# Conditioned token mixing, grouped-query attention, state-space convolution and low-rank gated feed-forward

A Trainium2 kernel in raw Bass, and a series of changes to it. Each change is traced through the code, then its result is given.

The kernel runs three phases, `weights_and_ssm`, `attention` and `ssm_and_ffn`, each a block in which every engine has its own instruction stream and semaphores alone order the streams. The first phase loads weights on the sync queue, gathers the conditioning rows `wg` with a one-hot matmul into `pg`, folds `wdk` with `wupk` and `wupv` in four blocks `m` of three matmul groups over six PSUM banks, and builds the state-space kernel on the vector, scalar and tensor engines. Each folded block passes through one of two `wkv` slots, chosen by `m % 2`: the scalar engine writes most columns, the vector engine writes the rotary columns from `wkr`, and the sync queue stores the slot to DRAM. `unfolded` and `roped` order each store after its writers, and `wkv_out` orders the reuse of a slot after its store. The attention phase then loops over quarters of the tokens with weights split into high and low parts, and the last phase applies the convolution and the gated feed-forward.

## The inputs

The reference program's inputs, by name, type and shape:

~~~text
x: float32 [128, 32, 512]
itok_B_0_15: int32 [128]
itok_B_78_3631: int32 [128]
L0_cond_weights: float32 [16, 32, 32]
L0_attn_Wq: float32 [4096, 512]
L0_attn_Wkr: float32 [512, 512]
L0_attn_Wdk: float32 [512, 512]
L0_attn_Wupk: float32 [512, 512]
L0_attn_Wupv: float32 [1024, 512]
L0_attn_Wo: float32 [512, 4096]
L0_cond2_log_dt: float32 [32]
L0_cond2_C: float32 [32, 64, 2]
L0_cond2_log_A_real: float32 [32, 64]
L0_cond2_A_imag: float32 [32, 64]
L0_cond2_D: float32 [32]
L0_ffn_W: float32 [512, 512]
L0_ffn_b: float32 [512]
L0_ffn_A: float32 [512, 32]
L0_ffn_Bmat: float32 [32, 512]
L0_ffn_LiMEs: float32 [8, 32]
~~~

## The kernel

This version passes the check below. Parts that the changes do not touch are left out, as marked.

~~~python
from contextlib import ExitStack
import math
import numpy as np
import concourse.bass as bass
from concourse import mybir
F32 = mybir.dt.float32
F32R = mybir.dt.float32r
I32 = mybir.dt.int32
ALU = mybir.AluOpType
ACT = mybir.ActivationFunctionType
AX = mybir.AxisListType
P = 128
BATCH, SEQ, DM = 128, 32, 512
TOK = BATCH * SEQ
KB = DM // P
KVH, GRP, HD = 8, 4, 128
CH = 512
BCH = CH // SEQ
QTOK = 1024
NQ = TOK // QTOK
UPQ = KVH * (QTOK // CH)
TPC = CH // P
NST, NSTATE = 16, 64
NE, RANK = 8, 32
NC_, NF_ = 16, 32
NSEC = 5
SECW = [NC_, NC_, NF_, 1, 1]
SECO = [0, NC_, 2 * NC_, 2 * NC_ + NF_, 2 * NC_ + NF_ + 1]
NANG = 2 * NC_ + NF_ + 2
KPAD = P - 1 + DM + 1
SCALE = 1.0 / math.sqrt(HD)
TWO_PI = 2.0 * math.pi
PI_HEAD = 6.28125
PI_MID = float(np.float32(np.round((TWO_PI - PI_HEAD) * 2 ** 22) / 2 ** 22))
PI_TAIL = TWO_PI - PI_HEAD - PI_MID
LN2_HEAD = float(np.float32(np.round(math.log(2.0) * 2 ** 12) / 2 ** 12))
LN2_TAIL = math.log(2.0) - LN2_HEAD
MAGIC = float(1.5 * 2 ** 23)
C_ROPE = 0
C_MASK = C_ROPE + 4 * SEQ
C_ID = C_MASK + SEQ
C_PIDX = C_ID + P
C_LAG = C_PIDX + KB
C_PHASE = C_LAG + NANG
C_W = C_PHASE + 2 * NSEC
def constants():
    c = np.zeros((P, C_W), np.float32)
    inv = 1.0 / 10000.0 ** (np.arange(0, HD, 2, dtype=np.float32) / HD)
    freqs = np.outer(np.arange(SEQ, dtype=np.float32), inv)
    emb = np.concatenate([freqs, freqs], -1)
    cos, sin = np.cos(emb).T, np.sin(emb).T
    sin = np.concatenate([-sin[:64], sin[64:]], 0)
    roped = (np.arange(HD) % 64 < 32)[:, None]
    c[:, 0:SEQ], c[:, SEQ:2 * SEQ] = cos, sin
    c[:, 2 * SEQ:3 * SEQ], c[:, 3 * SEQ:4 * SEQ] = np.where(roped, cos, 1.0), np.where(roped, sin, 0.0)
    pos = np.arange(P) % SEQ
    c[:, C_MASK:C_MASK + SEQ] = np.where(np.arange(SEQ)[None] <= pos[:, None], 0.0, -1e9)
# ... lines 58 to 67 left out
NCH = TOK // CH
HQ = GRP * CH
class Shared:
    pass
def shared(nc, ctx):
    def sb(name, shape, dt=F32):
        return ctx.enter_context(nc.sbuf_tensor(name, shape, dt))
    def sem(name):
        return ctx.enter_context(nc.semaphore(name))
# ... lines 77 to 99 left out
def load_tokens(sp, io, sh, q):
    for i in range(2):
        sp.dma_start(sh.xt[:, 4 * i:4 * i + 4, :],
                     io["x_tok"][bass.ds(q * QTOK + i * 512, 512), :].rearrange("(t p) f -> p t f", p=P))\
          .then_inc(sh.x_in, 16)
def load_cond(sp, scratch, sh, q):
    for b in range(4):
        sp.dma_start(sh.bdc[32 * b:32 * b + 32, :, 32 * b:32 * b + 32],
                     scratch["wg"].rearrange("(t b) (c d) -> b c t d", b=4, c=SEQ)
                     [b, :, bass.ds(q * (QTOK // P), QTOK // P), :]).then_inc(sh.bdc_in, 16)
def load_queries(sp, io, sh, kind, place, head):
    src = io["wqT"].rearrange("(k p) (m n) -> p k m n", p=P, n=GRP * HD)[
        :, 2 * kind:2 * kind + 2, bass.ds(head, 1), :]
    sp.dma_start(sh.stage[:, place % 2, :, :].unsqueeze(2), src).then_inc(sh.stage_in[place % 2], 16)
def load_toeplitz(sp, scratch, sh, dst, s, i):
    base = scratch["kpad"][bass.ds(s, 1), 0:DM]
    src = bass.AP(tensor=base.tensor, offset=base.offset, ap=[[1, P], [1, DM]])
    sp.dma_start(dst, src).then_inc(sh.toep_in[i], 16)
def weights_and_ssm(nc, io, scratch, sh):
    with ExitStack() as ctx:
        def sb(name, shape, dt=F32):
            return ctx.enter_context(nc.sbuf_tensor(name, shape, dt))
        def sem(name):
            return ctx.enter_context(nc.semaphore(name))
        cst = sh.cst
        wdk = sb("a_wdk", [P, KB, DM])
        wupk = sb("a_wupk", [P, KB, DM])
        wupv = sb("a_wupv", [P, KB, KVH * HD])
        wkr = sb("a_wkr", [P, KB, DM])
        wkv = sb("a_wkv", [P, 2, KVH, 2 * HD])
        condi = sb("a_condi", [NST, BATCH], I32)
        condf = sb("a_condf", [NST, BATCH])
        onehot = sb("a_onehot", [NST, BATCH])
        wcond = sb("a_wcond", [NST, SEQ * SEQ])
        wg = sb("a_wg", [P, SEQ * SEQ])
        par = sb("a_par", [P, 5, SEQ])
        dskip = sb("a_dskip", [1, SEQ])
        eab = sb("a_eab", [P, 2, SEQ])
        ek = sb("a_ek", [P, 2, SEQ])
        er_ = sb("a_er", [P, 2, SEQ])
        ei_ = sb("a_ei", [P, 2, SEQ], I32)
        xy = sb("a_xy", [P, 2, SEQ])
        tnh = sb("a_tnh", [P, SEQ])
        mag = sb("a_mag", [P, SEQ, NC_ + NF_])
        ang = sb("a_ang", [P, SEQ, NANG])
        turn = sb("a_turn", [P, SEQ, NANG])
        sn = sb("a_sn", [P, SEQ, NANG])
        tmp = sb("a_tmp", [P, 16, SEQ])
        lft = sb("a_lft", [P, SEQ, NC_])
        lf2 = sb("a_lf2", [P, SEQ, NC_])
        rgt = sb("a_rgt", [P, SEQ, NF_])
        kern, zrow = sh.kern, sh.zrow
        pe = [ctx.enter_context(nc.psum_tensor(f"a_pe{i}", [P, 512], F32)) for i in range(6)]
        pg = ctx.enter_context(nc.psum_tensor("a_pg", [P, 2, 512], F32))
        cst_in, ssm_in, cond_in = sh.cst_in, sem("a_ssm_in"), sem("a_cond_in")
        wdk_in, wupk_in, wupv_in, wkr_in = (sem(f"a_{x}_in") for x in ("wdk", "wupk", "wupv", "wkr"))
        hot = sem("a_hot")
        gathered = sem("a_gathered")
        wg_ready = sem("a_wg_ready")
        folded = sem("a_folded")
        unfolded = sem("a_unfolded")
        roped = sem("a_roped")
        xy_ready, mag_ready = sem("a_xy_ready"), sem("a_mag_ready")
        mags, ang_ready, sines = sem("a_mags"), sem("a_ang_ready"), sem("a_sines")
        factors = sem("a_factors")
        kernel_mm = sem("a_kernel_mm")
        kern_ready = sem("a_kern_ready")
        zeroed = sem("a_zeroed")
        chain = sem("a_chain")
        wg_out = sem("a_wg_out")
        wkv_out = [sem("a_wkv_out0"), sem("a_wkv_out1")]
        block = ctx.enter_context(nc.Block())
        @block.sync
        def _(sp):
            sp.dma_start(cst[:], io["consts"]).then_inc(cst_in, 16)
            sp.dma_start(condi[:], io["cond"].partition_broadcast(NST)).then_inc(cond_in, 16)
            for n, name in ((0, "log_A_real"), (2, "A_imag"), (3, "C_re"), (4, "C_im")):
                for half in range(2):
                    sp.dma_start(par[half * NSTATE:(half + 1) * NSTATE, n, :], io[name]).then_inc(ssm_in, 16)
            sp.dma_start(par[:, 1, :], io["log_dt"].partition_broadcast(P)).then_inc(ssm_in, 16)
            sp.dma_start(dskip[:], io["D"].rearrange("(a h) -> a h", a=1)).then_inc(ssm_in, 16)
            sp.dma_start(wcond[:], io["w_cond"]).then_inc(cond_in, 16)
            sp.dma_start(wdk[:], io["wdk"].rearrange("(c p) n -> p c n", p=P)).then_inc(wdk_in, 16)
            sp.dma_start(wupk[:], io["wupkT"].rearrange("(c p) n -> p c n", p=P)).then_inc(wupk_in, 16)
            sp.dma_start(wupv[:], io["wupvT"].rearrange("(c p) n -> p c n", p=P)).then_inc(wupv_in, 16)
            sp.dma_start(wkr[:], io["wkrT"].rearrange("(c p) n -> p c n", p=P)).then_inc(wkr_in, 16)
            sp.wait_ge(wg_ready, 2)
            sp.dma_start(scratch["wg"], wg[:]).then_inc(wg_out, 16)
            load_tokens(sp, io, sh, 0)
            for kind in range(2):
                sp.wait_ge(sh.w_lo_done, 2 * kind + 1)
                load_queries(sp, io, sh, kind, kind, 0)
            sp.wait_ge(wg_out, 16)
            load_cond(sp, scratch, sh, 0)
            sp.dma_start(sh.lens_i[:], io["length"].partition_broadcast(P)).then_inc(sh.len_in, 16)
            for m in range(KB):
                sp.wait_ge(unfolded, 3 * (m + 1))
                sp.wait_ge(roped, m + 1)
                sp.dma_start(scratch["wkv"][m], wkv[:, m % 2, :, :]).then_inc(wkv_out[m % 2], 16)
            sp.wait_ge(zeroed, 1)
            sp.dma_start(scratch["kpad"][:, 0:P - 1], zrow[:, 0:P - 1]).then_inc(sh.kpad_out, 16)
            sp.wait_ge(kern_ready, 3)
            sp.dma_start(scratch["kpad"][:, P - 1:P - 1 + DM].rearrange("h (a c) -> a h c", c=NF_),
                         kern).then_inc(sh.kpad_out, 16)
            sp.wait_ge(wkv_out[0], 32)
            sp.wait_ge(wkv_out[1], 32)
        @block.gpsimd
        def _(pool):
            pool.memset(sh.stage[:, 0, 0, 0:1], 0.0).then_inc(sh.w_lo_done, 1)
            pool.memset(sh.bdc[:], 0.0).then_inc(sh.w_lo_done, 1)
            pool.memset(sh.stage[:, 1, 0, 0:1], 0.0).then_inc(sh.w_lo_done, 1)
            pool.memset(zrow, 0.0).then_inc(zeroed, 1)
        @block.scalar
        def _(act):
            for j in range(2):
                act.wait_ge(gathered, j + 1)
                act.activation(wg[:, j * 512:(j + 1) * 512], pg[:, j, :], ACT.Copy).then_inc(wg_ready, 1)
            act.wait_ge(xy_ready, 1)
            act.activation(tnh[:], xy[:, 0, :], ACT.Tanh, scale=0.5).then_inc(mags, 1)
            act.wait_ge(mag_ready, 1)
            act.activation(mag[:], mag[:], ACT.Exp).then_inc(mags, 1)
            for m in range(KB):
                if m == 2:
                    act.wait_ge(ang_ready, 1)
                    act.activation(sn[:], ang[:], ACT.Sin).then_inc(sines, 1)
                if m >= 2:
                    act.wait_ge(wkv_out[m % 2], 16)
                act.wait_ge(folded, 3 * m + 1)
                act.activation(wkv[:, m % 2, :, 0:HD].rearrange("p h (a r) -> p h a r", a=2)[:, :, :, 32:64],
                               pe[m % 2 * 3][:].rearrange("p (h a r) -> p h a r", h=KVH, a=2), ACT.Copy).then_inc(unfolded, 1)
                for j in range(2):
                    act.wait_ge(folded, 3 * m + 2 + j)
                    act.activation(wkv[:, m % 2, 4 * j:4 * j + 4, HD:2 * HD],
                                   pe[m % 2 * 3 + 1 + j][:].rearrange("p (h d) -> p h d", h=4), ACT.Copy).then_inc(unfolded, 1)
        @block.tensor
        def _(t):
            t.wait_ge(hot, 1)
            for j in range(2):
                t.matmul(pg[:, j, :], onehot[:], wcond[:, j * 512:(j + 1) * 512],
                         start=True, stop=True).then_inc(gathered, 1)
            t.wait_ge(wdk_in, 16)
            t.wait_ge(wupk_in, 16)
            for m in range(KB):
                for j in range(3):
                    if m == 0 and j == 1:
                        t.wait_ge(wupv_in, 16)
                    if m >= 2:
                        t.wait_ge(unfolded, 3 * (m - 2) + j + 1)
                    for c in range(KB):
                        w = wupk[:, c, :] if j == 0 else wupv[:, c, (j - 1) * 512:j * 512]
                        mm = t.matmul(pe[m % 2 * 3 + j][:], wdk[:, c, m * P:(m + 1) * P], w, start=c == 0, stop=c == KB - 1)
                    mm.then_inc(folded, 1)
            t.wait_ge(factors, 2)
            t.wait_ge(wg_ready, 2)
            for h in range(SEQ):
                mm = t.matmul(pg[0:NC_, h // 16, (h % 16) * NF_:(h % 16 + 1) * NF_], lft[:, h, :], rgt[:, h, :],
                              start=True, stop=True)
            mm.then_inc(kernel_mm, 1)
        @block.vector
        def _(v):
            done = [0]
            def then(ins):
                done[0] += 1
                ins.then_inc(chain, 1)
                v.wait_ge(chain, done[0])
            def mul(out, a, b):
                then(v.tensor_tensor(out, a, b, ALU.mult))
            def add(out, a, b, op=ALU.add):
                then(v.tensor_tensor(out, a, b, op))
            v.wait_ge(cond_in, 32)
            v.wait_ge(cst_in, 16)
            then(v.tensor_copy(condf[:], condi[:]))
            v.tensor_scalar(onehot[:], condf[:], cst[0:NST, C_PIDX:C_PIDX + 1], None, ALU.is_equal).then_inc(hot, 1)
            ea, dt = eab[:, 0, :], eab[:, 1, :]
            x, y = xy[:, 0, :], xy[:, 1, :]
            v.wait_ge(ssm_in, 160)
            logs = par[:, 0:2, :]
            then(v.tensor_scalar(ek[:], logs, 1.0 / math.log(2.0), MAGIC, ALU.mult, ALU.add))
            then(v.tensor_scalar(ek[:], ek[:], -MAGIC, -126.0, ALU.add, ALU.max))
            then(v.tensor_scalar(ek[:], ek[:], 127.0, None, ALU.min))
            then(v.scalar_tensor_tensor(er_[:], ek[:], -LN2_HEAD, logs, ALU.mult, ALU.add))
            then(v.scalar_tensor_tensor(er_[:], ek[:], -LN2_TAIL, er_[:], ALU.mult, ALU.add))
            then(v.tensor_scalar(ek[:], ek[:], 127.0, None, ALU.add))
            then(v.tensor_copy(ei_[:], ek[:]))
            then(v.tensor_scalar(ei_[:], ei_[:], 23, None, ALU.logical_shift_left))
            then(v.tensor_scalar(eab[:], er_[:], 1.0 / math.factorial(8), None, ALU.mult))
            for order in range(7, 0, -1):
                then(v.scalar_tensor_tensor(eab[:], eab[:], 1.0 / math.factorial(order), er_[:], ALU.add, ALU.mult))
# ... lines 288 to 296 left out
                cst[:, C_LAG:C_LAG + NANG].unsqueeze(1).to_broadcast([P, SEQ, NANG]))
            for s in range(NSEC):
                a, b = SECO[s], SECO[s] + SECW[s]
                then(v.tensor_scalar(turn[:, :, a:b], ang[:, :, a:b], 1.0 / TWO_PI,
                                     cst[:, C_PHASE + s:C_PHASE + s + 1], ALU.mult, ALU.add))
            then(v.tensor_scalar(turn[:], turn[:], MAGIC, None, ALU.add))
            then(v.tensor_scalar(turn[:], turn[:], -MAGIC, None, ALU.add))
            for part in (PI_HEAD, PI_MID, PI_TAIL):
                then(v.scalar_tensor_tensor(ang[:], turn[:], -part, ang[:], ALU.mult, ALU.add))
            for s in range(NSEC):
                a, b = SECO[s], SECO[s] + SECW[s]
                then(v.tensor_scalar(ang[:, :, a:b], ang[:, :, a:b],
                                     cst[:, C_PHASE + NSEC + s:C_PHASE + NSEC + s + 1], None, ALU.add))
            then(v.tensor_scalar(turn[:], ang[:], 1.0 / TWO_PI, MAGIC, ALU.mult, ALU.add))
            then(v.tensor_scalar(turn[:], turn[:], -MAGIC, None, ALU.add))
            then(v.scalar_tensor_tensor(ang[:], turn[:], -TWO_PI, ang[:], ALU.mult, ALU.add))
            then(v.tensor_scalar(ang[:], ang[:], 3.1415925, None, ALU.min))
            v.tensor_scalar(ang[:], ang[:], -3.1415925, None, ALU.max).then_inc(ang_ready, 1)
            v.wait_ge(wkr_in, 16)
            for m in range(KB):
                if m >= 2:
                    v.wait_ge(wkv_out[m % 2], 16)
                v.tensor_copy(wkv[:, m % 2, :, 0:HD].rearrange("p h (a r) -> p h a r", a=2)[:, :, :, 0:32],
                              wkr[:, m, :].rearrange("p (h a r) -> p h a r", h=KVH, a=2)).then_inc(roped, 1)
            em, e0, s2, er, ei, ar2, inv, mr, mi, cr, ci, t0, t1 = [tmp[:, i, :] for i in range(13)]
            v.wait_ge(mags, 2)
            then(v.tensor_scalar(e0, tnh[:], -1.0, 1.0, ALU.mult, ALU.add))
            then(v.reciprocal(em, e0))
            then(v.scalar_tensor_tensor(em, em, 2.0, tnh[:], ALU.mult, ALU.mult))
            v.wait_ge(sines, 1)
            sh, chf = sn[:, :, SECO[3]], sn[:, :, SECO[4]]
            mul(s2, sh, sh)
            then(v.tensor_scalar(s2, s2, 2.0, None, ALU.mult))
            then(v.tensor_scalar(t0, s2, -1.0, 1.0, ALU.mult, ALU.add))
            mul(er, em, t0)
            add(er, er, s2, ALU.subtract)
            mul(t1, sh, chf)
            then(v.tensor_scalar(e0, em, 1.0, 2.0, ALU.add, ALU.mult))
            mul(ei, e0, t1)
            ai = par[:, 2, :]
            mul(ar2, ea, ea)
            mul(t0, ai, ai)
# ... lines 339 to 363 left out
            for j in range(2):
                v.tensor_copy(kern[:, 16 * j:16 * j + 16, :], pg[0:NC_, j, :].rearrange("p (h c) -> p h c", h=16))\
                 .then_inc(kern_ready, 1)
            v.wait_ge(kern_ready, 2)
            v.tensor_tensor(kern[0:1, :, 0], kern[0:1, :, 0], dskip[:], ALU.add).then_inc(kern_ready, 1)
def attention(nc, io, scratch, sh):
    with ExitStack() as ctx:
        def sb(name, shape, dt=F32):
            return ctx.enter_context(nc.sbuf_tensor(name, shape, dt))
        def sem(name):
            return ctx.enter_context(nc.semaphore(name))
# ... lines 375 to 377 left out
        h_hi, h_lo = sb("h_hi", [P, KB, QTOK], F32R), sb("h_lo", [P, KB, QTOK], F32R)
        wq_hi, wq_lo = (sb(f"wq_{x}", [P, 2, KB, GRP * HD], F32R) for x in ("hi", "lo"))
        wkv_hi, wkv_lo = (sb(f"wkv_{x}", [P, 2, KB, 2 * HD], F32R) for x in ("hi", "lo"))
        wo_hi, wo_lo = (sb(f"wo_{x}", [P, GRP, DM], F32R) for x in ("hi", "lo"))
        v_hi, v_lo = (sb(f"v_{x}", [P, TPC, HD], F32R) for x in ("hi", "lo"))
        pr = sb("b_pr", [P, GRP * TPC, SEQ])
        red = sb("b_red", [P, 2, GRP * TPC])
# ... lines 385 to 387 left out
        proj = [ctx.enter_context(nc.psum_tensor(f"proj{i}", [P, 512], F32)) for i in range(3)]
        ps = ctx.enter_context(nc.psum_tensor("scores", [P, 512], F32))
        ob = [ctx.enter_context(nc.psum_tensor(f"outs{i}", [P, 512], F32)) for i in range(4)]
# ... lines 391 to 416 left out
        ROPED = (Q0, Q1, Q2, KEYS, Q3)
        ropes = {"q": (cst[:, C_ROPE:C_ROPE + SEQ], cst[:, C_ROPE + SEQ:C_ROPE + 2 * SEQ]),
                 "k": (cst[:, C_ROPE + 2 * SEQ:C_ROPE + 3 * SEQ], cst[:, C_ROPE + 3 * SEQ:C_ROPE + 4 * SEQ])}
        def head(i):
            return 3 if i == Q3 else i
        def target(i):
            return kT[:] if i == KEYS else qT[:, head(i), :]
        def by_position(ap):
            return ap.rearrange("p (b s) -> p b s", s=SEQ)
        def table(i, which):
            return ropes["k" if i == KEYS else "q"][which].unsqueeze(1).to_broadcast([P, BCH, SEQ])
        QA, QB, OA, OB, KV = range(5)
        FIRST_PIECES = ((0, QA, 0), (1, QB, 0), (2, KV, 0))
        def pieces(w, kinds, last=False):
            if last:
                return [(5 * w + 3 + kind - OA, kind, w) for kind in kinds if kind in (OA, OB)]
            return [(5 * w + 3 + kind, kind, 1 - w) for kind in kinds]
        def half(kind, part, w, j):
            if kind == KV:
                return (wkv_hi, wkv_lo)[part][:, w, 2 * j:2 * j + 2, :].rearrange("p k n -> p (k n)")
            if kind in (OA, OB):
                return (wo_hi, wo_lo)[part][:, 2 * (kind - OA) + j, :]
            return (wq_hi, wq_lo)[part][:, w, 2 * kind + j, :]
        def prev(n):
            return not isinstance(n, int) or n > 0
        def early(u, last):
            return pieces(u // 2 % 2, (OA, OB), last) if u % 2 else []
        def late(u, last):
            return pieces(u // 2 % 2, (KV,) if u % 2 else (QA, QB), last)
        def schedule(eng, mix, step, finish):
            def middle(q, last):
                with eng.Fori(0, 3) as j:
                    for u in range(1, 5):
                        step(u, q * UPQ + j * 4 + u, q * 4 + j + u // 4, q, False)
                for u in range(13, 16):
                    step(u, q * UPQ + u, q * 4 + 3, q, last and u >= 14)
            mix(0)
            step(0, 0, 0, 0, False)
            with eng.Fori(0, NQ - 1) as q:
                middle(q, False)
                step(0, q * UPQ + UPQ, q * 4 + 4, q + 1, False)
            middle(NQ - 1, True)
            finish(NQ * UPQ)
        def mixes(u, last):
            return u == UPQ - 1 and not last
        MIX_TILES = ((0, 1, 2), (3, 4, 5), (6, 7), ())
        @block.sync
        def _(sp):
            def load_sums(c, start):
                sp.dma_start(acc[:, c, :, :],
                             io["xT"].rearrange("(o p) t -> p o t", p=P)[:, :, bass.ds(start, CH)])\
                  .then_inc(acc_in[c], 16)
            def store_sums(q, c):
                sp.wait_ge(acc_done, q * (4 * UPQ) + 4 * (UPQ + c))
                sp.wait_ge(cst_in, 16)
                sp.dma_start(scratch["x2T"][bass.ds(q * 2 + c, 1)].rearrange("a p o t -> (a p) o t"),
                             acc[:, c, :, :]).then_inc(acc_out[c], 16)
            def load_piece(pair, place, kind, own, following):
                sp.wait_ge(w_lo_done, pair * 20 + (2 * place + 1))
                sp.wait_ge(cst_in, 16)
                if kind in (QA, QB):
                    load_queries(sp, io, sh, kind, place, following)
                    return
                dst = stage[:, place % 2, :, :]
                if kind == KV:
                    src = scratch["wkv"].rearrange("k p h n -> p k h n")[:, :, bass.ds(following, 1), :]
                    dst = dst.rearrange("p a (k n) -> p (a k) n", k=2).unsqueeze(2)
                else:
                    g = 2 * (kind - OA)
                    src = io["woT"].rearrange("(h g p) o -> p h g o", p=P, g=GRP)[:, bass.ds(own, 1), g:g + 2, :]
                    dst = dst.unsqueeze(1)
                sp.dma_start(dst, src).then_inc(stage_in[place % 2], 16)
            def load_pair(pair, in_quarter, after, last, q=None):
                for w in range(2):
                    own = in_quarter * 2 + w
                    following = after if w else in_quarter * 2 + 1
                    if q is not None and w == 0:
                        store_sums(q, 0)
                    final = last and w == 1
                    for place, kind, _ in pieces(w, (QA, QB), final):
                        load_piece(pair, place, kind, own, following)
                    if q is not None and w == 0:
                        next_sums(q, 0)
                        store_sums(q, 1)
# ... lines 501 to 503 left out
            def next_sums(q, c):
                sp.wait_ge(acc_out[c], q * 16 + 16)
                sp.wait_ge(cst_in, 16)
                load_sums(c, q * QTOK + (QTOK + c * CH))
# ... lines 508 to 520 left out
            with sp.Fori(1, 3) as p:
                load_pair((NQ - 1) * 4 + p, p, p * 2 + 2, False)
            load_pair(NQ * 4 - 1, 3, 0, True)
            def load_x2(c):
                sp.dma_start(sh.x2[:, c, :, :], scratch["x2T"][c]).then_inc(sh.x2_in, 16)
# ... lines 526 to 530 left out
            for i in range(2):
                load_toeplitz(sp, scratch, sh, bdc[:, 4 * i:4 * i + 4, :].rearrange("p t c -> p (t c)"), i, i)
            sp.wait_ge(w_lo_done, 3 + 6 + 10 * NQ * KVH - 6)
            load_x2(2)
            sp.wait_ge(scores_done, NQ * UPQ)
# ... lines 536 to 539 left out
        @block.gpsimd
        def _(pool):
            pool.memset(diag_hi[:].bitcast(F32), 0.0).then_inc(cleared, 1)
            pool.memset(diag_lo[:].bitcast(F32), 0.0).then_inc(cleared, 1)
            pool.wait_ge(cst_in, 16)
            def split(pair, listed):
                for place, kind, w in listed:
                    for j in range(2):
                        pool.wait_ge(w_hi_done, pair * 20 + (2 * place + j + 1))
                        pool.tensor_tensor(half(kind, 1, w, j), stage[:, place % 2, j, :],
                                           half(kind, 0, w, j).bitcast(F32), ALU.subtract).then_inc(w_lo_done, 1)
            def rotate(i, n):
                r = ROPED.index(i)
                pool.wait_ge(swap_done, n * 5 + (r + 1))
                s = by_position(swapped[:, r, :])
                pool.tensor_tensor(s, s, table(i, 1), ALU.mult).then_inc(sin_done, 1)
                pool.wait_ge(sin_done, n * 5 + (r + 1))
                pool.wait_ge(cos_done, n * 5 + (r + 1))
                pool.tensor_tensor(target(i), target(i), swapped[:, r, :], ALU.add).then_inc(rope_done, 1)
            def step(u, n, pair, q, last):
                for i in (Q0, Q1, Q2):
                    rotate(i, n)
                split(pair, early(u, last))
                for i in (KEYS, Q3):
                    rotate(i, n)
                split(pair, late(u, last))
            def mix(q):
                split(0, FIRST_PIECES)
            schedule(pool, mix, step, lambda n: None)
        @block.scalar
        def _(act):
            act.wait_ge(cst_in, 16)
            def split(pair, listed, n):
                for place, kind, w in listed:
# ... lines 574 to 576 left out
                    for j in range(2):
                        act.activation(half(kind, 0, w, j), stage[:, place % 2, j, :], ACT.Copy)\
                           .then_inc(w_hi_done, 1)
            def swap(i, n):
                act.wait_ge(proj_done, n * 6 + (i + 1))
                r = ROPED.index(i)
                act.activation(swapped[0:64, r, :], proj[i % 3][64:128, :], ACT.Copy)
                act.activation(swapped[64:128, r, :], proj[i % 3][0:64, :], ACT.Copy).then_inc(swap_done, 1)
            def exps(n):
                act.wait_ge(smax, n * 6 - 3)
                act.activation(pr[:], sc[:], ACT.Exp, scale=SCALE).then_inc(exp_done, 1)
            def by_tile(ap, b):
                return ap[32 * b:32 * b + 32, :, :].rearrange("p (t g) k -> p t (g k)", t=TPC)
            def diag_parts(n):
                act.wait_ge(keys_done, n)
                for b in range(4):
                    act.activation(diag_hi[32 * b:32 * b + 32, :, b, :], by_tile(sc, b), ACT.Copy)\
                       .then_inc(diag_hi_done, 1)
            def out_hi(n):
                for t in range(TPC):
                    act.wait_ge(pv_done, n * 4 + (t - 3))
                    act.activation(o_hi[:, :, t * P:(t + 1) * P].rearrange("p g (b s) -> p b g s", b=4),
                                   ob[t][:].rearrange("p (b g s) -> p b g s", b=4, g=GRP), ACT.Copy)\
                       .then_inc(o_hi_done, 1)
            def h_hi_tile(t, q, banks=proj):
                act.wait_ge(h_mm, q * (QTOK // P) + (t + 1))
                act.activation(h_hi[:, :, t * P:(t + 1) * P], banks[t % len(banks)][:].rearrange("p (k t) -> p k t", k=KB),
                               ACT.Copy).then_inc(h_hi_done, 1)
            def step(u, n, pair, q, last):
                swap(Q0, n)
# ... lines 607 to 614 left out
                act.wait_ge(proj_done, n * 6 + (VALUES + 1))
                act.activation(vT[:], proj[VALUES % 3][:], ACT.Copy).then_inc(vT_done, 1)
                if prev(n):
                    out_hi(n)
# ... lines 619 to 622 left out
                act.wait_ge(v_mm, n + 1)
                act.activation(v_hi[:], ps[:].rearrange("p (t d) -> p t d", t=TPC), ACT.Copy).then_inc(v_hi_done, 1)
                split(pair, late(u, last), n)
            def mix(q):
                split(0, FIRST_PIECES[:2], 0)
                for t in range(QTOK // P):
                    h_hi_tile(t, q, first_banks)
                act.wait_ge(cleared, 2)
                act.wait_ge(sh.kpad_out, 32)
                split(0, FIRST_PIECES[2:], 0)
            def finish(n):
                exps(n)
                diag_parts(n)
                out_hi(n)
            schedule(act, mix, step, finish)
        @block.vector
        def _(v):
# ... lines 640 to 643 left out
            def per_row(ap):
                return ap.unsqueeze(2).to_broadcast([P, GRP * TPC, SEQ])
# ... lines 646 to 671 left out
            def v_low(n):
                v.wait_ge(v_hi_done, n + 1)
                v.tensor_tensor(v_lo[:], ps[:].rearrange("p (t d) -> p t d", t=TPC), v_hi[:].bitcast(F32),
                                ALU.subtract).then_inc(v_lo_done, 1)
            def cosine(i, n):
                v.wait_ge(swap_done, n * 5 + (ROPED.index(i) + 1))
                v.tensor_tensor(by_position(target(i)), by_position(proj[i % 3][:]), table(i, 0), ALU.mult)\
                 .then_inc(cos_done, 1)
# ... lines 680 to 682 left out
                    def view(o):
                        return o[:, :, t * P:(t + 1) * P].rearrange("p g (b s) -> p b g s", b=4)
                    v.tensor_tensor(view(o_lo), ob[t][:].rearrange("p (b g s) -> p b g s", b=4, g=GRP),
                                    view(o_hi).bitcast(F32), ALU.subtract).then_inc(o_lo_done, 1)
            def h_lo_tile(t, q, banks=proj):
                v.wait_ge(h_hi_done, q * (QTOK // P) + (t + 1))
                h = slice(t * P, (t + 1) * P)
                v.tensor_tensor(h_lo[:, :, h], banks[t % len(banks)][:].rearrange("p (k t) -> p k t", k=KB),
                                h_hi[:, :, h].bitcast(F32), ALU.subtract).then_inc(h_lo_done, 1)
            def accumulate(n, c, tiles=((),) * KB, q=None, unit=True):
                for o in range(KB):
                    v.wait_ge(wo_done, n * 4 + (o - 3))
                    a = acc[:, c, o, :]
                    v.tensor_tensor(a, a, ob[o][:], ALU.add).then_inc(acc_done, 1)
                    for t in tiles[o]:
                        h_lo_tile(t, q)
                    if o == KB - 2 and unit:
                        v_low(n)
            def step(u, n, pair, q, last):
# ... lines 702 to 722 left out
            def mix(q):
                for t in range(QTOK // P):
                    h_lo_tile(t, q, first_banks)
            def finish(n):
                softmax_front(n)
                softmax_back(n)
                diag_parts(n)
                out_lo(n)
                accumulate(n, 1, unit=False)
            schedule(v, mix, step, finish)
        @block.tensor
        def _(t_):
# ... lines 735 to 741 left out
            def item(i, u, n):
                w, c = (u // 2) % 2, u % 2
                if i >= KEYS:
                    t_.wait_ge(cos_done, n * 5 + (i - KEYS + 1))
                elif prev(n) and i == Q0:
                    t_.wait_ge(cos_done, n * 5 - 1)
                elif prev(n) and i == Q1:
                    t_.wait_ge(vT_done, n)
                elif prev(n):
# ... lines 751 to 753 left out
                m = {KEYS: 0, VALUES: 1}.get(i, head(i))
                cols = slice(m * HD, (m + 1) * HD)
                product(proj[i % 3][:], lambda k: (wh[:, w, k, cols], wl[:, w, k, cols]),
                        lambda k: (h_hi[:, k, tok], h_lo[:, k, tok]), KB).then_inc(proj_done, 1)
            def turn_values(n):
                t_.wait_ge(vT_done, n + 1)
                if prev(n):
                    t_.wait_ge(turned, n)
                for t in range(TPC):
                    mm = t_.transpose(ps[:, t * HD:(t + 1) * HD], vT[:, t * P:(t + 1) * P], cst[:, C_ID:C_ID + P])
                mm.then_inc(v_mm, 1)
            def values(n):
# ... lines 766 to 771 left out
            def output(n, o):
                cols = slice(o * P, (o + 1) * P)
                product(ob[o][:],
                        lambda g: (wo_hi[:, g, cols], wo_lo[:, g, cols]),
                        lambda g: (o_hi[:, g, :], o_lo[:, g, :]), GRP).then_inc(wo_done, 1)
            def mix_tile(t, q, banks=proj):
                if t >= len(banks):
                    t_.wait_ge(h_lo_done, q * (QTOK // P) + (t - 2))
                for k in range(KB):
                    mm = t_.matmul(banks[t % len(banks)][:, k * P:(k + 1) * P], xt[:, t, k * P:(k + 1) * P], bdc[:, t, :],
                                   start=True, stop=True)
                mm.then_inc(h_mm, 1)
            def mix_inputs(q):
                t_.wait_ge(bdc_in, q * 64 + 64)
                t_.wait_ge(x_in, q * 32 + 32)
            def scores(n):
                t_.wait_ge(rope_done, n * 5 + 5)
                t_.wait_ge(v_lo_done, n + 1)
                for b in range(BCH):
                    s = slice(b * SEQ, (b + 1) * SEQ)
                    r = 32 * (b % 4)
                    mm = t_.matmul(ps[r:r + 32, (b // 4) * P:(b // 4 + 1) * P].rearrange("p (g s) -> p g s", g=GRP),
                                   kT[:, s], qT[:, :, s], start=True, stop=True)
                mm.then_inc(scores_done, 1)
            def step(u, n, pair, q, last):
# ... lines 797 to 825 left out
            def mix(q):
                mix_inputs(q)
                for t in range(QTOK // P):
                    mix_tile(t, q, first_banks)
                t_.wait_ge(h_lo_done, QTOK // P)
            def finish(n):
                values(n)
                t_.wait_ge(o_lo_done, n * 4)
                for o in range(KB):
                    output(n, o)
            schedule(t_, mix, step, finish)
def ssm_and_ffn(nc, io, scratch, sh, out):
    ANCH = TOK // 2
    NT = ANCH // P
    EARLY = 2
    SPLIT = 3
    HU = 4
    with ExitStack() as ctx:
        def sb(name, shape, dt=F32):
            return ctx.enter_context(nc.sbuf_tensor(name, shape, dt))
        def sem(name):
            return ctx.enter_context(nc.semaphore(name))
# ... lines 848 to 872 left out
        bank = [ctx.enter_context(nc.psum_tensor(f"c_ps{i}", [P, 512], F32)) for i in range(8)]
# ... lines 874 to 890 left out
        def at_position(ap, s):
            return ap.rearrange("p o (b s) -> p o b s", s=SEQ)[:, :, :, bass.ds(s, 1)]
        def x2_at_position(blocks, s):
            return x2[:, :, 0:blocks, :].rearrange("p c o (b s) -> p o c b s", s=SEQ)[:, :, :, :, bass.ds(s, 1)]\
                .rearrange("p o c b s -> p o c (b s)")
        def x2_chunk(c, o):
            return x2[:, bass.ds(c, 1), o, :].rearrange("p a t -> p (a t)")
        @block.sync
        def _(sp):
            for i in range(2, HU):
                load_toeplitz(sp, scratch, sh, toep[i], i, i)
            with sp.Fori(0, SEQ // HU - 1) as g:
                for i in range(HU):
                    sp.wait_ge(conv_done, g * HU + (i + 1))
                    sp.wait_ge(cst_in, 16)
                    load_toeplitz(sp, scratch, sh, toep[i], g * HU + (HU + i), i)
            sp.dma_start(wT[:], io["wT"].rearrange("(k p) n -> p k n", p=P)).then_inc(par_in, 16)
            sp.dma_start(wza[:], io["wza"].rearrange("(k p) n -> p k n", p=P)).then_inc(par_in, 16)
            for i in range(3):
                sp.dma_start(bmat[i * RANK:(i + 1) * RANK, :], io["bmat"]).then_inc(par_in, 16)
            sp.dma_start(limes[:], io["limes"]).then_inc(par_in, 16)
            sp.dma_start(bias[:], io["bias"]).then_inc(par_in, 16)
            sp.dma_start(bias8[RANK:, :], io["bias8"].rearrange("(p a) -> p a", a=1)).then_inc(par_in, 16)
            sp.wait_ge(pick_clear, 1)
            sp.dma_start(pick[0:RANK, 0:NE], io["limesT"]).then_inc(pick_in, 16)
            sp.dma_start(pick[RANK:, NE:], io["consts"][0:NE, C_ID:C_ID + NE]).then_inc(pick_in, 16)
            def store(c, finished):
                for o in range(KB):
                    sp.wait_ge(finished, c * KB + (KB + o + 1))
                    sp.wait_ge(cst_in, 16)
                    sp.dma_start(out[o * P:(o + 1) * P, bass.ds(c * CH, CH)], fin[:, o, :])\
                      .then_inc(out_done[o], 16)
            with sp.Fori(0, SPLIT) as c:
                store(c + SPLIT, base_done)
                store(c, fin_done)
            with sp.Fori(2 * SPLIT, NCH) as c:
                store(c, base_done)
            for o in range(KB):
                sp.wait_ge(out_done[o], NCH * 16)
        @block.gpsimd
        def _(pool):
            pool.memset(pick[:], 0.0).then_inc(pick_clear, 1)
            pool.wait_ge(peak_local, 1)
            pool.partition_all_reduce(big[:, 1, :], big[:, 0, :], P, bass.bass_isa.ReduceOp.max)\
                .then_inc(peak_all, 1)
        @block.tensor
        def _(t_):
# ... lines 938 to 988 left out
            for i in range(4):
# ... lines 990 to 992 left out
                t_.matmul(bank[4 + i % 2][0:RANK, :], limes[:], wgt[:, i * 512:(i + 1) * 512],
                          start=True, stop=True).then_inc(mix_mm, 1)
            with t_.Fori(EARLY, SPLIT) as c:
                base(c, False)
# ... lines 997 to 999 left out
            with t_.Fori(0, SPLIT) as c:
                base(c + SPLIT, True)
                for o in range(KB):
                    t_.wait_ge(fin_done, c * KB + (o + 1))
                    t_.matmul(bank[4 + o][:], b_split[:, o * P:(o + 1) * P], z_split[:, bass.ds(c * CH, CH)],
                              start=True, stop=True).then_inc(delta_mm, 1)
            with t_.Fori(2 * SPLIT, NCH) as c:
                base(c, True)
        @block.scalar
        def _(act):
            act.wait_ge(par_in, 8 * 16)
            with act.Fori(0, NCH // 2) as c:
                for i in range(2):
                    act.wait_ge(zh_mm, c * 2 + (i + 1))
                    cols = bass.ds(c * (2 * CH) + i * CH, CH)
                    act.activation(zh[0:RANK, cols], bank[4 + i][0:RANK, :], ACT.Copy).then_inc(zh_done, 1)
                    act.activation(zh[RANK:RANK + NE, cols], bank[4 + i][RANK:RANK + NE, :], ACT.Identity, bias=bias8[RANK:, :])\
                       .then_inc(zh_done, 1)
            act.wait_ge(g_exp_in, 1)
            act.activation(g1[:], g0[:], ACT.Exp).then_inc(g_exp, 1)
            act.wait_ge(g_exp_in, 2)
            act.activation(g2[:], g1[:], ACT.Exp, scale=-2.0).then_inc(g_exp, 1)
            for i in range(4):
                cols = slice(i * 1024, (i + 1) * 1024)
                act.wait_ge(mix_done, i + 1)
                act.activation(z_split[0:RANK, cols], zh[0:RANK, cols], ACT.Copy).then_inc(z_hi_done, 1)
                act.activation(z_split[RANK:2 * RANK, cols], zh[0:RANK, cols], ACT.Copy).then_inc(z_dup_done, 1)
        @block.vector
        def _(v):
            done = [0]
            def then(ins):
                done[0] += 1
                ins.then_inc(chain, 1)
                v.wait_ge(chain, done[0])
            def per_token(ap):
                return ap.unsqueeze(2).to_broadcast([P, NT, NE])
# ... lines 1036 to 1052 left out
            v.tensor_reduce(big[:, 0, :], gate[:].rearrange("p t (s e) -> p s t e", s=2), AX.XY, ALU.max,
                            apply_absolute_value=True).then_inc(peak_local, 1)
            def base(c):
                for o in range(KB):
                    v.wait_ge(base_mm, c * KB + (o + 1))
                    xs = x2_chunk(c, o)
                    v.scalar_tensor_tensor(xs, bank[o][:], bias[:, o:o + 1], xs, ALU.add, ALU.add)\
                     .then_inc(base_done, 1)
# ... lines 1061 to 1114 left out
            def last_sum(c, used):
                for o in range(KB):
                    v.wait_ge(delta_mm, c * KB + (o + 1))
                    v.wait_ge(out_done[o], used * 16)
                    v.tensor_tensor(fin[:, o, :], bank[4 + o][:], x2_chunk(c, o), ALU.add)\
                     .then_inc(fin_done, 1)
# ... lines 1121 to 1127 left out
def program(nc, io, out):
    scratch = {
        "wg": nc.dram_tensor("wg_scratch", [BATCH, SEQ * SEQ], F32, kind="Internal").ap(),
        "wkv": nc.dram_tensor("wkv_scratch", [KB, P, KVH, 2 * HD], F32, kind="Internal").ap(),
        "kpad": nc.dram_tensor("kpad_scratch", [SEQ, KPAD], F32, kind="Internal").ap(),
        "x2T": nc.dram_tensor("x2T_scratch", [NCH - 2, P, KB, CH], F32, kind="Internal").ap(),
# ... lines 1134 to 1142 left out
    def rev(a, axis):
        a = np.moveaxis(a, axis, 0)
        a = a.reshape(KB, P, *a.shape[1:])[:, ::-1].reshape(a.shape)
        return np.moveaxis(a, 0, axis)
# ... lines 1147 to 1159 left out
def kernel(**inputs):
# ... lines 1161 to 1164 left out
    for name, a in layouts(**{k: np.asarray(v) for k, v in inputs.items()}).items():
        a = np.ascontiguousarray(a)
        arrays[f"in_{name}"] = a
        io[name] = nc.dram_tensor(f"in_{name}", a.shape, mybir.dt.from_np(a.dtype), kind="ExternalInput").ap()
    out = nc.dram_tensor("out", [DM, TOK], F32, kind="ExternalOutput").ap()
# ... lines 1170 to 1174 left out
~~~

## The check

Each version is built for the chip and then run in the instruction-level simulator with its race detector on. The run must end, and the outputs must be finite and agree with the reference within bounds. A version can fail by a data race (a PSUM bank conflict among them), a semaphore race, a deadlock, NaN or inf, wrong values, a read of memory that it has not written, or a refusal by the build. The simulator fills memory that was never written with NaN and refuses most reads of bytes that still belong to an earlier tile.

## Change 1, to the kernel above

~~~diff
--- before.py
+++ after.py
@@ -179,8 +179,10 @@
             sp.dma_start(par[:, 1, :], io["log_dt"].partition_broadcast(P)).then_inc(ssm_in, 16)
             sp.dma_start(dskip[:], io["D"].rearrange("(a h) -> a h", a=1)).then_inc(ssm_in, 16)
             sp.dma_start(wcond[:], io["w_cond"]).then_inc(cond_in, 16)
-            sp.dma_start(wdk[:], io["wdk"].rearrange("(c p) n -> p c n", p=P)).then_inc(wdk_in, 16)
-            sp.dma_start(wupk[:], io["wupkT"].rearrange("(c p) n -> p c n", p=P)).then_inc(wupk_in, 16)
+            for i in (0, 2):
+                for dst, name, done in ((wdk, "wdk", wdk_in), (wupk, "wupkT", wupk_in)):
+                    sp.dma_start(dst[:, i:i + 2, :], io[name].rearrange("(c p) n -> p c n", p=P)[:, i:i + 2, :])\
+                      .then_inc(done, 16)
             sp.dma_start(wupv[:], io["wupvT"].rearrange("(c p) n -> p c n", p=P)).then_inc(wupv_in, 16)
             sp.dma_start(wkr[:], io["wkrT"].rearrange("(c p) n -> p c n", p=P)).then_inc(wkr_in, 16)
             sp.wait_ge(wg_ready, 2)
@@ -237,8 +239,6 @@
             for j in range(2):
                 t.matmul(pg[:, j, :], onehot[:], wcond[:, j * 512:(j + 1) * 512],
                          start=True, stop=True).then_inc(gathered, 1)
-            t.wait_ge(wdk_in, 16)
-            t.wait_ge(wupk_in, 16)
             for m in range(KB):
                 for j in range(3):
                     if m == 0 and j == 1:
@@ -246,6 +246,9 @@
                     if m >= 2:
                         t.wait_ge(unfolded, 3 * (m - 2) + j + 1)
                     for c in range(KB):
+                        if m == 0 and j == 0 and c % 2 == 0:
+                            t.wait_ge(wdk_in, 8 * c + 16)
+                            t.wait_ge(wupk_in, 8 * c + 16)
                         w = wupk[:, c, :] if j == 0 else wupv[:, c, (j - 1) * 512:j * 512]
                         mm = t.matmul(pe[m % 2 * 3 + j][:], wdk[:, c, m * P:(m + 1) * P], w, start=c == 0, stop=c == KB - 1)
                     mm.then_inc(folded, 1)
~~~

The loads of `wdk` and `wupk` are each split into two halves on the semaphore they already used, and the tensor engine waits inside its first group, for 16 before chunk 0 and 32 before chunk 2. Two things are to be checked: whether `wdk_in` and `wupk_in` at 16 mean that the first halves have landed, and whether the waits of the first group cover every later read.

The transfer into `dst[:, i:i + 2, :]` runs for `i` at 0 and 2, so `wdk_in` gets 16 for chunks 0 and 1 and another 16 for chunks 2 and 3, and `wupk_in` likewise. The sync queue has no wait among these four transfers, so both that raise `wdk_in` can be in flight together. With `c` at 0, `t.wait_ge(wdk_in, 8 * c + 16)` asks for 16 of a final 32. The Trainium skill, page "DMA: Bandwidth & Descriptors", states that a transfer's 16 is made up by up to 16 DMA engines finishing independently, and that two transfers in flight on one semaphore can fill each other's count. Increments of the second half can complete the 16 while part of chunk 0 or 1 is missing, so the first fold matmul may read stale `wdk`. `wupk_in` has the same ambiguity.

With `c` at 2 both waits ask for 32, the full total, and every later read of `wdk` and `wupk` follows them on the tensor queue. That place holds; the wait for 16 is a semaphore race.

Verdict: it fails with a semaphore race.

Result: the version failed with a semaphore race.

~~~text
SemaphoreRace: PE (I-153) waits for semaphore $116 a_wdk_in >= 16, which can be met by SP (I-65) (incremented it to 16) and also by SP (I-67) (incremented it to 32): on hardware the wait may pass after either.
~~~

## Change 2, to the kernel above

~~~diff
--- before.py
+++ after.py
@@ -152,7 +152,9 @@
         pe = [ctx.enter_context(nc.psum_tensor(f"a_pe{i}", [P, 512], F32)) for i in range(6)]
         pg = ctx.enter_context(nc.psum_tensor("a_pg", [P, 2, 512], F32))
         cst_in, ssm_in, cond_in = sh.cst_in, sem("a_ssm_in"), sem("a_cond_in")
-        wdk_in, wupk_in, wupv_in, wkr_in = (sem(f"a_{x}_in") for x in ("wdk", "wupk", "wupv", "wkr"))
+        wupv_in, wkr_in = sem("a_wupv_in"), sem("a_wkr_in")
+        keys_in = [sem("a_keys_in0"), sem("a_keys_in1")]
+        wcond_in = sem("a_wcond_in")
         hot = sem("a_hot")
         gathered = sem("a_gathered")
         wg_ready = sem("a_wg_ready")
@@ -179,8 +181,10 @@
             sp.dma_start(par[:, 1, :], io["log_dt"].partition_broadcast(P)).then_inc(ssm_in, 16)
             sp.dma_start(dskip[:], io["D"].rearrange("(a h) -> a h", a=1)).then_inc(ssm_in, 16)
             sp.dma_start(wcond[:], io["w_cond"]).then_inc(cond_in, 16)
-            sp.dma_start(wdk[:], io["wdk"].rearrange("(c p) n -> p c n", p=P)).then_inc(wdk_in, 16)
-            sp.dma_start(wupk[:], io["wupkT"].rearrange("(c p) n -> p c n", p=P)).then_inc(wupk_in, 16)
+            for i in (0, 2):
+                for dst, name in ((wdk, "wdk"), (wupk, "wupkT")):
+                    sp.dma_start(dst[:, i:i + 2, :], io[name].rearrange("(c p) n -> p c n", p=P)[:, i:i + 2, :])\
+                      .then_inc(keys_in[i // 2], 16)
             sp.dma_start(wupv[:], io["wupvT"].rearrange("(c p) n -> p c n", p=P)).then_inc(wupv_in, 16)
             sp.dma_start(wkr[:], io["wkrT"].rearrange("(c p) n -> p c n", p=P)).then_inc(wkr_in, 16)
             sp.wait_ge(wg_ready, 2)
@@ -209,16 +213,23 @@
             pool.memset(sh.bdc[:], 0.0).then_inc(sh.w_lo_done, 1)
             pool.memset(sh.stage[:, 1, 0, 0:1], 0.0).then_inc(sh.w_lo_done, 1)
             pool.memset(zrow, 0.0).then_inc(zeroed, 1)
+            pool.wait_ge(wkr_in, 16)
+            for m in range(KB):
+                if m >= 2:
+                    pool.wait_ge(wkv_out[m % 2], 16)
+                pool.tensor_copy(wkv[:, m % 2, :, 0:HD].rearrange("p h (a r) -> p h a r", a=2)[:, :, :, 0:32],
+                              wkr[:, m, :].rearrange("p (h a r) -> p h a r", h=KVH, a=2)).then_inc(roped, 1)
         @block.scalar
         def _(act):
-            for j in range(2):
-                act.wait_ge(gathered, j + 1)
-                act.activation(wg[:, j * 512:(j + 1) * 512], pg[:, j, :], ACT.Copy).then_inc(wg_ready, 1)
             act.wait_ge(xy_ready, 1)
             act.activation(tnh[:], xy[:, 0, :], ACT.Tanh, scale=0.5).then_inc(mags, 1)
             act.wait_ge(mag_ready, 1)
             act.activation(mag[:], mag[:], ACT.Exp).then_inc(mags, 1)
             for m in range(KB):
+                if m == 1:
+                    for j in range(2):
+                        act.wait_ge(gathered, j + 1)
+                        act.activation(wg[:, j * 512:(j + 1) * 512], pg[:, j, :], ACT.Copy).then_inc(wg_ready, 1)
                 if m == 2:
                     act.wait_ge(ang_ready, 1)
                     act.activation(sn[:], ang[:], ACT.Sin).then_inc(sines, 1)
@@ -233,12 +244,12 @@
                                    pe[m % 2 * 3 + 1 + j][:].rearrange("p (h d) -> p h d", h=4), ACT.Copy).then_inc(unfolded, 1)
         @block.tensor
         def _(t):
-            t.wait_ge(hot, 1)
-            for j in range(2):
-                t.matmul(pg[:, j, :], onehot[:], wcond[:, j * 512:(j + 1) * 512],
-                         start=True, stop=True).then_inc(gathered, 1)
-            t.wait_ge(wdk_in, 16)
-            t.wait_ge(wupk_in, 16)
+            def gather():
+                t.wait_ge(hot, 1)
+                t.wait_ge(wcond_in, 16)
+                for j in range(2):
+                    t.matmul(pg[:, j, :], onehot[:], wcond[:, j * 512:(j + 1) * 512],
+                             start=True, stop=True).then_inc(gathered, 1)
             for m in range(KB):
                 for j in range(3):
                     if m == 0 and j == 1:
@@ -246,9 +257,13 @@
                     if m >= 2:
                         t.wait_ge(unfolded, 3 * (m - 2) + j + 1)
                     for c in range(KB):
+                        if m == 0 and j == 0 and c % 2 == 0:
+                            t.wait_ge(keys_in[c // 2], 32)
                         w = wupk[:, c, :] if j == 0 else wupv[:, c, (j - 1) * 512:j * 512]
                         mm = t.matmul(pe[m % 2 * 3 + j][:], wdk[:, c, m * P:(m + 1) * P], w, start=c == 0, stop=c == KB - 1)
                     mm.then_inc(folded, 1)
+                if m == 0:
+                    gather()
             t.wait_ge(factors, 2)
             t.wait_ge(wg_ready, 2)
             for h in range(SEQ):
@@ -266,7 +281,7 @@
                 then(v.tensor_tensor(out, a, b, ALU.mult))
             def add(out, a, b, op=ALU.add):
                 then(v.tensor_tensor(out, a, b, op))
-            v.wait_ge(cond_in, 32)
+            v.wait_ge(cond_in, 16)
             v.wait_ge(cst_in, 16)
             then(v.tensor_copy(condf[:], condi[:]))
             v.tensor_scalar(onehot[:], condf[:], cst[0:NST, C_PIDX:C_PIDX + 1], None, ALU.is_equal).then_inc(hot, 1)
@@ -312,12 +327,6 @@
             then(v.scalar_tensor_tensor(ang[:], turn[:], -TWO_PI, ang[:], ALU.mult, ALU.add))
             then(v.tensor_scalar(ang[:], ang[:], 3.1415925, None, ALU.min))
             v.tensor_scalar(ang[:], ang[:], -3.1415925, None, ALU.max).then_inc(ang_ready, 1)
-            v.wait_ge(wkr_in, 16)
-            for m in range(KB):
-                if m >= 2:
-                    v.wait_ge(wkv_out[m % 2], 16)
-                v.tensor_copy(wkv[:, m % 2, :, 0:HD].rearrange("p h (a r) -> p h a r", a=2)[:, :, :, 0:32],
-                              wkr[:, m, :].rearrange("p (h a r) -> p h a r", h=KVH, a=2)).then_inc(roped, 1)
             em, e0, s2, er, ei, ar2, inv, mr, mi, cr, ci, t0, t1 = [tmp[:, i, :] for i in range(13)]
             v.wait_ge(mags, 2)
             then(v.tensor_scalar(e0, tnh[:], -1.0, 1.0, ALU.mult, ALU.add))
~~~

The key weights load in halves on `keys_in`, the gather moves behind the first fold and waits on `wcond_in`, and the `wkr` copies move from the vector engine to GpSimd. Two things are to be checked: whether `cond_in` at 16 means that `condi` has landed, and whether a transfer raises `wcond_in` to the 16 that `gather()` waits for.

The sync queue issues the load of `condi` with `.then_inc(cond_in, 16)`, then ten loads on `ssm_in`, then `sp.dma_start(wcond[:], io["w_cond"]).then_inc(cond_in, 16)`, with no wait between them. The total on `cond_in` is 32, but the vector engine now asks `v.wait_ge(cond_in, 16)`. The Trainium skill, page "DMA: Bandwidth & Descriptors", states that only a full count proves landing and that two transfers in flight can mix their increments on one semaphore. Part of the 16 can come from `wcond` while `condi` is incomplete, and the copy into `condf` may read stale indices. This wait is a semaphore race.

`wcond_in` is new in this diff, which gives it a declaration and a wait; the load of `wcond` still names `cond_in`. So `gather()` would stand at 0 against 16, `gathered` and `wg_ready` would stay 0, and the scalar and sync queues would halt: a second fault, a deadlock. The race is met first, because the vector engine's wait opens its stream, while `gather()` follows twelve matmuls.

Verdict: it fails with a semaphore race.

Result: the version failed with a semaphore race.

~~~text
SemaphoreRace: SP (I-64) increments semaphore 115:a_cond_in from 16 to 32 and is not ordered after DVE (I-254)'s wait for it >= 16, which can be met by SP (I-53) (incremented it to 16) and also by this update: on hardware the wait may pass after either.
~~~

## Change 3, to the kernel above

~~~diff
--- before.py
+++ after.py
@@ -152,7 +152,9 @@
         pe = [ctx.enter_context(nc.psum_tensor(f"a_pe{i}", [P, 512], F32)) for i in range(6)]
         pg = ctx.enter_context(nc.psum_tensor("a_pg", [P, 2, 512], F32))
         cst_in, ssm_in, cond_in = sh.cst_in, sem("a_ssm_in"), sem("a_cond_in")
-        wdk_in, wupk_in, wupv_in, wkr_in = (sem(f"a_{x}_in") for x in ("wdk", "wupk", "wupv", "wkr"))
+        wupv_in, wkr_in = sem("a_wupv_in"), sem("a_wkr_in")
+        keys_in = [sem("a_keys_in0"), sem("a_keys_in1")]
+        wcond_in = sem("a_wcond_in")
         hot = sem("a_hot")
         gathered = sem("a_gathered")
         wg_ready = sem("a_wg_ready")
@@ -179,8 +181,10 @@
             sp.dma_start(par[:, 1, :], io["log_dt"].partition_broadcast(P)).then_inc(ssm_in, 16)
             sp.dma_start(dskip[:], io["D"].rearrange("(a h) -> a h", a=1)).then_inc(ssm_in, 16)
             sp.dma_start(wcond[:], io["w_cond"]).then_inc(cond_in, 16)
-            sp.dma_start(wdk[:], io["wdk"].rearrange("(c p) n -> p c n", p=P)).then_inc(wdk_in, 16)
-            sp.dma_start(wupk[:], io["wupkT"].rearrange("(c p) n -> p c n", p=P)).then_inc(wupk_in, 16)
+            for i in (0, 2):
+                for dst, name in ((wdk, "wdk"), (wupk, "wupkT")):
+                    sp.dma_start(dst[:, i:i + 2, :], io[name].rearrange("(c p) n -> p c n", p=P)[:, i:i + 2, :])\
+                      .then_inc(keys_in[i // 2], 16)
             sp.dma_start(wupv[:], io["wupvT"].rearrange("(c p) n -> p c n", p=P)).then_inc(wupv_in, 16)
             sp.dma_start(wkr[:], io["wkrT"].rearrange("(c p) n -> p c n", p=P)).then_inc(wkr_in, 16)
             sp.wait_ge(wg_ready, 2)
@@ -237,8 +241,6 @@
             for j in range(2):
                 t.matmul(pg[:, j, :], onehot[:], wcond[:, j * 512:(j + 1) * 512],
                          start=True, stop=True).then_inc(gathered, 1)
-            t.wait_ge(wdk_in, 16)
-            t.wait_ge(wupk_in, 16)
             for m in range(KB):
                 for j in range(3):
                     if m == 0 and j == 1:
@@ -246,6 +248,8 @@
                     if m >= 2:
                         t.wait_ge(unfolded, 3 * (m - 2) + j + 1)
                     for c in range(KB):
+                        if m == 0 and j == 0 and c % 2 == 0:
+                            t.wait_ge(keys_in[c // 2], 32)
                         w = wupk[:, c, :] if j == 0 else wupv[:, c, (j - 1) * 512:j * 512]
                         mm = t.matmul(pe[m % 2 * 3 + j][:], wdk[:, c, m * P:(m + 1) * P], w, start=c == 0, stop=c == KB - 1)
                     mm.then_inc(folded, 1)
~~~

The loads of `wdk` and `wupk` are split into halves that share one semaphore per half in `keys_in`, the tensor engine waits for 32 before chunks 0 and 2, and `wcond_in` is declared. Two things are to be checked: whether `keys_in[c // 2]` at 32 means that both tensors' chunks of that half have landed, and whether every later fold's reads follow both waits.

For `i` at 0 and 2 the inner loop loads two chunks of `wdk` and two of `wupk`, each with `.then_inc(keys_in[i // 2], 16)`. So `keys_in[0]` is raised by exactly two transfers, 32 in all, and `keys_in[1]` by the other two. `t.wait_ge(keys_in[c // 2], 32)` asks for that whole total, and no mixture of partial increments reaches 32 before both transfers have delivered everything. Chunks 0 and 1 of both tensors have therefore landed before the matmul with `c` at 0, and chunks 2 and 3 before the one with `c` at 2.

The condition `m == 0 and j == 0 and c % 2 == 0` places both waits in the first group. The tensor queue issues the groups with `j` at 1 and 2, and all of `m` 1 to 3, behind them, so every further read of `wdk` and `wupk` follows both. `wcond_in` is declared but nothing waits for it: `wcond` still counts on `cond_in`, whose total of 32 the vector engine awaits before `hot`, and `hot` guards the gather.

Verdict: it passes the check.

Result: the version passed the check.

## Change 4, on top of change 3

~~~diff
--- before.py
+++ after.py
@@ -175,17 +175,20 @@
         def _(sp):
             sp.dma_start(cst[:], io["consts"]).then_inc(cst_in, 16)
             sp.dma_start(condi[:], io["cond"].partition_broadcast(NST)).then_inc(cond_in, 16)
+            def load_keys(i):
+                for dst, name in ((wdk, "wdk"), (wupk, "wupkT")):
+                    sp.dma_start(dst[:, 2 * i:2 * i + 2, :],
+                                 io[name].rearrange("(c p) n -> p c n", p=P)[:, 2 * i:2 * i + 2, :])\
+                      .then_inc(keys_in[i], 16)
+            load_keys(0)
             for n, name in ((0, "log_A_real"), (2, "A_imag"), (3, "C_re"), (4, "C_im")):
                 for half in range(2):
                     sp.dma_start(par[half * NSTATE:(half + 1) * NSTATE, n, :], io[name]).then_inc(ssm_in, 16)
             sp.dma_start(par[:, 1, :], io["log_dt"].partition_broadcast(P)).then_inc(ssm_in, 16)
             sp.dma_start(dskip[:], io["D"].rearrange("(a h) -> a h", a=1)).then_inc(ssm_in, 16)
-            sp.dma_start(wcond[:], io["w_cond"]).then_inc(cond_in, 16)
-            for i in (0, 2):
-                for dst, name in ((wdk, "wdk"), (wupk, "wupkT")):
-                    sp.dma_start(dst[:, i:i + 2, :], io[name].rearrange("(c p) n -> p c n", p=P)[:, i:i + 2, :])\
-                      .then_inc(keys_in[i // 2], 16)
+            load_keys(1)
             sp.dma_start(wupv[:], io["wupvT"].rearrange("(c p) n -> p c n", p=P)).then_inc(wupv_in, 16)
+            sp.dma_start(wcond[:], io["w_cond"]).then_inc(wcond_in, 16)
             sp.dma_start(wkr[:], io["wkrT"].rearrange("(c p) n -> p c n", p=P)).then_inc(wkr_in, 16)
             sp.wait_ge(wg_ready, 2)
             sp.dma_start(scratch["wg"], wg[:]).then_inc(wg_out, 16)
@@ -223,6 +226,10 @@
             act.wait_ge(mag_ready, 1)
             act.activation(mag[:], mag[:], ACT.Exp).then_inc(mags, 1)
             for m in range(KB):
+                if m == 1:
+                    for j in range(2):
+                        act.wait_ge(gathered, j + 1)
+                        act.activation(wg[:, j * 512:(j + 1) * 512], pg[:, j, :], ACT.Copy).then_inc(wg_ready, 1)
                 if m == 2:
                     act.wait_ge(ang_ready, 1)
                     act.activation(sn[:], ang[:], ACT.Sin).then_inc(sines, 1)
@@ -237,10 +244,12 @@
                                    pe[m % 2 * 3 + 1 + j][:].rearrange("p (h d) -> p h d", h=4), ACT.Copy).then_inc(unfolded, 1)
         @block.tensor
         def _(t):
-            t.wait_ge(hot, 1)
-            for j in range(2):
-                t.matmul(pg[:, j, :], onehot[:], wcond[:, j * 512:(j + 1) * 512],
-                         start=True, stop=True).then_inc(gathered, 1)
+            def gather():
+                t.wait_ge(hot, 1)
+                t.wait_ge(wcond_in, 16)
+                for j in range(2):
+                    t.matmul(pg[:, j, :], onehot[:], wcond[:, j * 512:(j + 1) * 512],
+                             start=True, stop=True).then_inc(gathered, 1)
             for m in range(KB):
                 for j in range(3):
                     if m == 0 and j == 1:
@@ -253,6 +262,8 @@
                         w = wupk[:, c, :] if j == 0 else wupv[:, c, (j - 1) * 512:j * 512]
                         mm = t.matmul(pe[m % 2 * 3 + j][:], wdk[:, c, m * P:(m + 1) * P], w, start=c == 0, stop=c == KB - 1)
                     mm.then_inc(folded, 1)
+                if m == 0:
+                    gather()
             t.wait_ge(factors, 2)
             t.wait_ge(wg_ready, 2)
             for h in range(SEQ):
@@ -270,7 +281,7 @@
                 then(v.tensor_tensor(out, a, b, ALU.mult))
             def add(out, a, b, op=ALU.add):
                 then(v.tensor_tensor(out, a, b, op))
-            v.wait_ge(cond_in, 32)
+            v.wait_ge(cond_in, 16)
             v.wait_ge(cst_in, 16)
             then(v.tensor_copy(condf[:], condi[:]))
             v.tensor_scalar(onehot[:], condf[:], cst[0:NST, C_PIDX:C_PIDX + 1], None, ALU.is_equal).then_inc(hot, 1)
@@ -316,12 +327,6 @@
             then(v.scalar_tensor_tensor(ang[:], turn[:], -TWO_PI, ang[:], ALU.mult, ALU.add))
             then(v.tensor_scalar(ang[:], ang[:], 3.1415925, None, ALU.min))
             v.tensor_scalar(ang[:], ang[:], -3.1415925, None, ALU.max).then_inc(ang_ready, 1)
-            v.wait_ge(wkr_in, 16)
-            for m in range(KB):
-                if m >= 2:
-                    v.wait_ge(wkv_out[m % 2], 16)
-                v.tensor_copy(wkv[:, m % 2, :, 0:HD].rearrange("p h (a r) -> p h a r", a=2)[:, :, :, 0:32],
-                              wkr[:, m, :].rearrange("p (h a r) -> p h a r", h=KVH, a=2)).then_inc(roped, 1)
             em, e0, s2, er, ei, ar2, inv, mr, mi, cr, ci, t0, t1 = [tmp[:, i, :] for i in range(13)]
             v.wait_ge(mags, 2)
             then(v.tensor_scalar(e0, tnh[:], -1.0, 1.0, ALU.mult, ALU.add))
~~~

The first key halves load earlier, `wcond` gets its own semaphore, the gather moves behind the first fold, the scalar engine gains `wg` copies at `m == 1`, and the vector engine's `wkr` copies are removed. Two things are to be checked: whether `wg_ready` at 2 follows the last write of `wg` and read of `pg`, and whether `wkv`'s rotary columns are written and `roped` raised.

The scalar block still opens with the loop that copies `pg[:, j, :]` into `wg[:, j * 512:(j + 1) * 512]`, and the diff adds the same two copies under `if m == 1:`. Four copies now raise `wg_ready` to 4, while `sp.wait_ge(wg_ready, 2)` and `t.wait_ge(wg_ready, 2)` are met by the first pair. The added copy with `j` at 0 waits for `gathered` at 1, already met before the first copy ran. The waits between the two are for `gathered`, `xy_ready`, `mag_ready` and `folded`; the scalar engine never waits for `wg_ready`. Issue order on a deeply pipelined engine is not a wait for completion, and nothing else orders the second write of `wg[:, 0:512]` after the first one's completion, so the two writes race. Both carry the same values, but the check fails a version for any data race.

The removed vector loop wrote the rotary columns and held the four increments of `roped`, and the diff puts nothing in its place. `sp.wait_ge(roped, m + 1)` would then wait forever, a second fault. The race is met first, because the scalar engine reaches `m == 1` without anything issued behind that wait.

Verdict: it fails with a data race.

Result: the version failed with a data race.

~~~text
RaceCondition: Single-core race (core 0)
WRITE(a_wg) without proper synchronization with prior op WRITE(a_wg) which is Activation instruction #1, but this WRITE is only synchronized with Activation instructions through #0.
Prior Instruction I-112 : ACT Activation wait:S[a_gathered]>=1 out=[dt.float32@a_wg_set:[[1024, 128], [1, 512]]] in=[dt.float32@a_pg_set:[[1024, 128], [1, 512]], 0, 1, 0] func=ActivationFunctionType.Copy  update:S[a_wg_ready]++1
Current Instruction I-126 : ACT Activation wait:S[a_gathered]>=1 out=[dt.float32@a_wg_set:[[1024, 128], [1, 512]]] in=[dt.float32@a_pg_set:[[1024, 128], [1, 512]], 0, 1, 0] func=ActivationFunctionType.Copy  update:S[a_wg_ready]++1
~~~
